# A change to a kernel

A Trainium2 kernel in raw Bass. Each change is traced through the code before it is run; then its result is given, and at the end why.

## The inputs

From the reference program:

~~~python
kernel_name = 'mk_early_fusion_embed_d1_tok_img1024_r4_407cf3'
~~~

The reference program's inputs, by name, type and shape:

~~~text
x: float32 [8, 1, 256, 256]
x_txt: int32 [8, 128]
L0_tok_vector_field: float32 [256, 256, 2]
L0_tok_nabla_w: float32 [2, 1, 3, 3]
L0_tok_div_w: float32 [1, 2, 3, 3]
L0_txt_emb: float32 [8000, 256]
L0_txt_Wq: float32 [4, 256, 256]
L0_txt_Wk: float32 [4, 256, 256]
L0_txt_Wv: float32 [4, 256, 256]
L0_txt_Wc: float32 [4, 256, 256]
L0_txt_W1: float32 [4, 256, 1024]
L0_txt_b1: float32 [4, 1024]
L0_txt_W2: float32 [4, 1024, 256]
L0_txt_b2: float32 [4, 256]
L0_txt_g1: float32 [4, 256]
L0_txt_be1: float32 [4, 256]
L0_txt_g2: float32 [4, 256]
L0_txt_be2: float32 [4, 256]
L0_attn_sink_bias: float32 []
L0_attn_Wq: float32 [256, 256]
L0_attn_bq: float32 [256]
L0_attn_Wk: float32 [64, 256]
L0_attn_bk: float32 [64]
L0_attn_Wv: float32 [64, 256]
L0_attn_bv: float32 [64]
L0_attn_Wo: float32 [256, 256]
L0_attn_bo: float32 [256]
L0_ffn_W_fc: float32 [1024, 256]
L0_ffn_W_proj: float32 [256, 1024]
~~~

## The kernel

This version passes the check below. Parts that the changes do not touch are left out, as marked.

~~~python
from contextlib import ExitStack
import concourse.bass as bass
from concourse import mybir
F32 = mybir.dt.float32
BF16 = mybir.dt.bfloat16
I32 = mybir.dt.int32
U32 = mybir.dt.uint32
ALU = mybir.AluOpType
ACT = mybir.ActivationFunctionType
AX = mybir.AxisListType
P = 128
B, IMG = 8, 256
D, KC = 256, 2
SEQ = 128
VOCAB = 8000
LAYERS, TH, TKD, M = 4, 16, 16, 1024
MC = M // P
TOK = IMG + SEQ
TT = TOK // P
WIN, FH, FKV, HD = 64, 8, 2, 32
EPS = 1e-5
ITERS = 10
PAIRS = B // 2
RPP = IMG // 64
SLOTS = 2 * ITERS
HALF = 8
MASKED = -65536.0
STEPS = 5
SCALE_T = float(TKD) ** -0.5
SCALE_F = float(HD) ** -0.5
ORDER = [("A", 0), ("A", 1), ("F", 0), ("A", 2), ("F", 1), ("A", 3), ("F", 2), ("F", 3)]
def build(nc, d, out):
    with ExitStack() as ctx:
        def sb(name, shape, dt=F32):
            return ctx.enter_context(nc.sbuf_tensor(name, shape, dt))
        def ps(name, shape, dt=F32):
            return ctx.enter_context(nc.psum_tensor(name, shape, dt))
        def sem(name):
            return ctx.enter_context(nc.semaphore(name))
        filtered = nc.dram_tensor("filtered", (2, B, IMG, IMG), F32, kind="Internal").ap()
        ident = sb("ident", [P, P])
# ... lines 42 to 44 left out
        edge = sb("edge", [1, P])
        ones = sb("ones", [P, 4 * P])
        mask = sb("mask", [P, 2, 4, P], BF16)
        head_mask = sb("head_mask", [P, 2])
        pow_half = sb("pow_half", [P, 4])
        row_mask = sb("row_mask", [P, 4])
        bq_m = sb("bq_m", [P, KC, 4])
# ... lines 52 to 63 left out
        w_attn = sb("w_attn", [P, KC, 4 * D])
        w1 = sb("w1", [P, KC, M])
        w2 = sb("w2", [P, MC, D])
        vecs = sb("vecs", [P, 5, D])
        b1 = sb("b1", [P, MC])
        hT = sb("hT", [P, KC, D])
        qm = sb("qm", [P, 2, KC, D])
        kT = sb("kT", [P, KC, D])
        v = sb("v", [P, 2, TH, TKD + 1])
        prob = sb("prob", [P, 2, HALF, P])
        probT = sb("probT", [P, HALF, P])
        neg_max = sb("neg_max", [P, 2, HALF])
        rden = sb("rden", [P, TH])
        attn = sb("attn", [P, 2, D])
        attnT = sb("attnT", [P, KC, D])
        hidT = sb("hidT", [P, MC, D])
        stats = sb("stats", [P, TT, 6])
# ... lines 81 to 101 left out
        bo_f = sb("bo_f", [P, D])
        sink = sb("sink", [P, 1])
        x = sb("x", [P, 2, TT, D])
        xn = sb("xn", [P, TT, D])
        xnT = sb("xnT", [P, KC, WIN + TOK])
        kT_f = sb("kT_f", [P, FKV, WIN + TOK])
        v_f = sb("v_f", [P, 2 * TT, FKV, HD + 1])
        sink_e = sb("sink_e", [P, 2, FH])
        rmax = sb("rmax", [P, 2, FH])
        den = sb("den", [P, FH])
        rden_f = sb("rden_f", [P, FH])
        attn_f = sb("attn_f", [P, TT, D])
        attnT_f = sb("attnT_f", [P, KC, TOK])
        xn2 = sb("xn2", [P, 2, TT, D])
        xn2T = sb("xn2T", [P, KC, TOK])
        hid_f = o_all[:, :, :, :].rearrange("p a r c -> p (a r c)")[:, 0:MC * TOK].rearrange("p (m t) -> p m t", m=MC)
        qz = f3[:, :, :, :].rearrange("p a r c -> p (a r c)")[:, 0:4 * KC * TOK].rearrange("p (r c t) -> p r c t", r=4, c=KC)
        spare = vf[:, :, :, :].rearrange("p a r c -> p (a r c)")
# ... lines 120 to 127 left out
        rows2 = lambda t: t.rearrange("p (r c) -> p r c", r=2)
        hid_flat = hidT[:].rearrange("p m n -> p (m n)")
        gen_vf = [rows2(hid_flat[:, 512 * k:512 * k + 512]) for k in range(2)]
        gen_q, gen_t = rows2(hid_flat[:, 1024:1536]), rows2(hid_flat[:, 1536:2048])
        qm_flat = qm[:].rearrange("p a c n -> p (a c n)")
        gen_g = [rows2(qm_flat[:, 512 * k:512 * k + 512]) for k in range(2)]
        probT_flat = probT[:].rearrange("p h k -> p (h k)")
        gen_o, gen_w = rows2(probT_flat[:, 0:512]), rows2(probT_flat[:, 512:1024])
        halo = ps("halo", [P, 2, IMG])
        ps_s = [ps(f"ps_s{i}", [P, HALF, P]) for i in range(2)]
        ps_t = ps("ps_t", [P, 2, 512])
        ps_m = ps("ps_m", [P, 512])
        s_flat = [t[:, :, :].rearrange("p h k -> p (h k)") for t in ps_s]
        quad = [s_flat[0][:, 0:512], s_flat[0][:, 512:1024], s_flat[1][:, 0:512], s_flat[1][:, 512:1024]]
# ... lines 142 to 144 left out
        names = [
            "l_vec", "l_attn", "l_w1", "l_w2", "l_bc", "l_tok", "l_img", "l_fus", "st_img", "st_out", "g_emb",
            "l_taps",
            "c_pool", "c_scaled", "c_idx", "c_general",
            "pe_hT", "pe_q", "pe_k", "pe_v", "pe_s", "pe_pT", "pe_o", "pe_oT", "pe_wc", "pe_h1T", "pe_ff1", "pe_ff2",
            "act_hT", "act_q", "act_k", "act_v", "act_exp", "act_pT", "act_oT", "act_h1T", "act_ff1",
            "dve_max", "dve_attn", "dve_wc", "dve_ln1", "dve_ff2", "h_ready", "dve_stat", "pool_rstd", "pool_eps",
            "pe_halo", "act_tanh", "act_img", "dve_flux", "dve_div",
            "f_xt", "f_xnT_ps", "f_xnT", "f_q_ps", "f_q", "f_k_ps", "f_k", "f_v_ps", "f_v", "f_s", "f_max", "f_exp", "f_sink",
# ... lines 154 to 159 left out
        s = {n: sem(n) for n in names}
        l_x = [sem(f"l_x{j}") for j in range(2)]
        block = ctx.enter_context(nc.Block())
        def head_of(g, hh):
            return 8 * (hh // 2 % 2) + 2 * (2 * g + hh // 4) + hh % 2
        @block.sync
        def _(sp):
            sp.dma_start(taps[:, 0:18], d["nabla_w"].partition_broadcast(P)).then_inc(s["l_taps"], 16)
# ... lines 168 to 242 left out
        def _(pool):
            c = 0
            def const(ins):
                nonlocal c
                ins.then_inc(s["c_pool"], 1)
                c += 1
                pool.wait_ge(s["c_pool"], c)
            const(pool.memset(ones[:], 1.0))
            const(pool.memset(mask[:], 0.0))
            const(pool.affine_select(out=ident[:], in_=ones[:, 0:P], compare_op=ALU.is_equal, fill=0.0, base=0, pattern=[[-1, P]], channel_multiplier=1))
            const(pool.tensor_copy(ident_h[:], ident[:]))
            const(pool.affine_select(out=up_shift[:], in_=ones[:, 0:P], compare_op=ALU.is_equal, fill=0.0, base=-1, pattern=[[-1, P]], channel_multiplier=1))
            const(pool.affine_select(out=down_shift[:], in_=ones[:, 0:P], compare_op=ALU.is_equal, fill=0.0, base=1, pattern=[[-1, P]], channel_multiplier=1))
            const(pool.memset(up_shift[:, 63:64], 0.0))
            const(pool.memset(down_shift[:, 64:65], 0.0))
            const(pool.memset(edge[:], 0.0))
            const(pool.memset(edge[:, 63:64], -1.0))
            const(pool.memset(edge[:, 127:128], -1.0))
            const(pool.memset(pow_half[:], -0.5))
            const(pool.memset(eps_c[:], EPS))
            for first in range(2):
                for half in range(2):
                    m = mask[64 * half:64 * half + 64, first]
                    const(pool.affine_select(out=m, in_=m, compare_op=ALU.is_gt, fill=MASKED, base=0, pattern=[[0, 4], [1, P]], channel_multiplier=-1))
                    const(pool.affine_select(out=m, in_=m, compare_op=ALU.is_ge, fill=MASKED, base=WIN, pattern=[[0, 4], [-1, P]], channel_multiplier=1))
                    if first and half == 0:
                        const(pool.affine_select(out=m, in_=m, compare_op=ALU.is_ge, fill=MASKED, base=-WIN, pattern=[[0, 4], [1, P]], channel_multiplier=0))
            for t in (v[:, :, :, TKD:], v_f[:, :, :, HD:]):
                const(pool.memset(t, 1.0))
            for t in (xnT[:, :, 0:WIN], kT_f[:, :, 0:WIN], p0[:, :, 0:1]):
                const(pool.memset(t, 0.0))
            const(pool.memset(u[:, :, IMG:], -1.0))
            pool.wait_ge(s["c_idx"], 1)
            for b in range(B):
                pool.indirect_dma_start(h[:, b, :], None, d["emb"], bass.IndirectOffsetOnAxis(ap=tok_idx[:, b:b + 1], axis=0)).then_inc(s["g_emb"], 16)
            with pool.Fori(0, 2 * LAYERS * PAIRS) as n:
                pool.wait_ge(s["dve_stat"], n + 1)
                pool.tensor_tensor(var_eps[:, 0:2], mv[:, 0:2, 1], eps_c[:, 0:2], ALU.add).then_inc(s["pool_eps"], 1)
                pool.wait_ge(s["pool_eps"], n + 1)
                pool.tensor_tensor(rstd[:, 0:2], var_eps[:, 0:2], pow_half[:, 0:2], ALU.pow).then_inc(s["pool_rstd"], 1)
            with pool.Fori(0, 2 * B) as n:
                pool.wait_ge(s["f_stat"], n + 1)
                pool.tensor_tensor(var_eps[:], mv[:, :, 1], eps_c[:, 0:TT], ALU.add).then_inc(s["f_eps"], 1)
                pool.wait_ge(s["f_eps"], n + 1)
                pool.tensor_tensor(rstd[:], var_eps[:], pow_half[:, 0:TT], ALU.pow).then_inc(s["f_rstd"], 1)
        N_CONST = 13 + 9 + 2 + 3 + 1
        @block.tensor
        def _(pe_):
            mm, tr = pe_.matmul, pe_.transpose
            def filter_slot(l, k):
                if k % 2 == 0:
                    pe_.wait_ge(s["act_tanh"], ITERS * l + k // 2 + 1)
                    mm(halo[:, 0], up_shift[:], u[:, 0, 0:IMG], start=True, stop=False)
                    mm(halo[:, 0], edge[:], ones[0:1, 0:IMG], start=False, stop=True).then_inc(s["pe_halo"], 1)
                else:
                    pe_.wait_ge(s["dve_flux"], ITERS * l + k // 2 + 1)
                    mm(halo[:, 1], down_shift[:], p1[:, RPP - 1], start=True, stop=True).then_inc(s["pe_halo"], 1)
            def scores(l, i, n):
                t, g = n // 2, n % 2
                if n == 0:
                    pe_.wait_ge(s["act_q"], 4 * l + i + 1)
                    pe_.wait_ge(s["act_k"], 4 * l + i + 1)
                    pe_.wait_ge(s["act_v"], 4 * l + i + 1)
                for hh in (0, 4, 1, 5, 2, 6, 3, 7):
                    r, c, odd = 32 * (2 * g + hh // 4), hh // 2 % 2, hh % 2
                    last = mm(ps_s[g][:, hh], qm[r:r + 32, odd, c, P * t:P * t + P], kT[r:r + 32, c, P * t:P * t + P], start=True, stop=True)
                last.then_inc(s["pe_s"], 1)
            def turn_probs(l, i, n, done):
                pe_.wait_ge(s["act_exp"], 16 * l + 4 * i + n + 1)
                if n == 0:
                    pe_.wait_ge(s["dve_ff2"], 4 * l + done + 1)
                    pe_.wait_ge(s["dve_wc"], 4 * l + i + 1)
                for hh in range(HALF):
                    last = tr(t_heads[:, hh], prob[:, n % 2, hh], ident[:])
                last.then_inc(s["pe_pT"], 1)
            def attend(l, i, n):
                t, g = n // 2, n % 2
                pe_.wait_ge(s["act_pT"], 16 * l + 4 * i + n + 1)
                if n == 2:
                    pe_.wait_ge(s["dve_attn"], 8 * l + 2 * i + 1)
                for hh in range(HALF):
                    head = head_of(g, hh)
                    last = mm(ps_m[:, 17 * head:17 * head + 17], probT[:, hh], v[:, t, head], start=True, stop=True)
                if g == 1:
                    last.then_inc(s["pe_o"], 1)
            def part_a(l, i, done, slot):
                pe_.wait_ge(s["h_ready"], 4 * l + i + 1)
                pe_.wait_ge(s["l_attn"], 16 * l + 16)
                for t in range(2):
                    for c in range(KC):
                        last = tr(ps_m[:, D * c + P * t:D * c + P * t + P], h[:, 2 * i + t, P * c:P * c + P], ident[:])
                last.then_inc(s["pe_hT"], 1)
                pe_.wait_ge(s["act_hT"], 4 * l + i + 1)
                for w, dst, done_s in ((0, quad[0], s["pe_q"]), (1, quad[1], s["pe_k"])):
                    for m in range(KC):
                        for c in range(KC):
                            last = mm(dst[:, D * m:D * m + D], w_attn[:, c, D * w + P * m:D * w + P * m + P], hT[:, c], start=(c == 0), stop=(c == KC - 1))
                    last.then_inc(done_s, 1)
                for t in range(2):
                    for c in range(KC):
                        last = mm(quad[2][:, D * t:D * t + D], hT[:, c, P * t:P * t + P], w_attn[:, c, 2 * D:3 * D], start=(c == 0), stop=(c == KC - 1))
                last.then_inc(s["pe_v"], 1)
                scores(l, i, 0)
                scores(l, i, 1)
                filter_slot(l, slot)
                turn_probs(l, i, 0, done)
                attend(l, i, 0)
                scores(l, i, 2)
                filter_slot(l, slot + 1)
                turn_probs(l, i, 1, done)
                attend(l, i, 1)
                scores(l, i, 3)
                filter_slot(l, slot + 2)
                turn_probs(l, i, 2, done)
                attend(l, i, 2)
                turn_probs(l, i, 3, done)
                attend(l, i, 3)
                filter_slot(l, slot + 3)
                pe_.wait_ge(s["dve_attn"], 8 * l + 2 * i + 2)
                for t in range(2):
                    for c in range(KC):
                        last = tr(ps_m[:, D * c + P * t:D * c + P * t + P], attn[:, t, P * c:P * c + P], ident[:])
                last.then_inc(s["pe_oT"], 1)
                pe_.wait_ge(s["act_oT"], 4 * l + i + 1)
                for t in range(2):
                    for c in range(KC):
                        last = mm(ps_t[:, 1, D * t:D * t + D], attnT[:, c, P * t:P * t + P], w_attn[:, c, 3 * D:4 * D], start=(c == 0), stop=(c == KC - 1))
                last.then_inc(s["pe_wc"], 1)
            def part_f(l, i, slot):
                pe_.wait_ge(s["dve_ln1"], 4 * l + i + 1)
                for t in range(2):
                    for c in range(KC):
                        last = tr(ps_m[:, D * c + P * t:D * c + P * t + P], h[:, 2 * i + t, P * c:P * c + P], ident[:])
                last.then_inc(s["pe_h1T"], 1)
                pe_.wait_ge(s["act_h1T"], 4 * l + i + 1)
                pe_.wait_ge(s["l_w1"], 16 * l + 16)
                for m in range(MC):
                    for c in range(KC):
                        last = mm(quad[m // 2][:, D * (m % 2):D * (m % 2) + D], w1[:, c, P * m:P * m + P], hT[:, c], start=(c == 0), stop=(c == KC - 1))
                    if m % 2:
                        last.then_inc(s["pe_ff1"], 1)
                pe_.wait_ge(s["l_w2"], 16 * l + 16)
                pe_.wait_ge(s["dve_ff2"], 4 * l + i + 1)
                for t in range(2):
                    for m in range(MC):
                        if t == 0 and m % 2 == 0:
                            pe_.wait_ge(s["act_ff1"], 16 * l + 4 * i + m // 2 + 1)
                        last = mm(ps_t[:, 0, D * t:D * t + D], hidT[:, m, P * t:P * t + P], w2[:, m], start=(m == 0), stop=(m == MC - 1))
                last.then_inc(s["pe_ff2"], 1)
                filter_slot(l, slot)
            pe_.wait_ge(s["c_pool"], N_CONST)
            with pe_.Fori(0, LAYERS) as l:
                slot = done = 0
                for what, i in ORDER:
                    if what == "A":
                        part_a(l, i, done, slot)
                        slot += 4
                    else:
                        part_f(l, i, slot)
                        slot += 1
                        done += 1
            def tile_scores(n, t):
                bank = ps_s[t % 2]
                if t == 2:
                    pe_.wait_ge(s["f_exp"], TT * n + 1)
                m = mask[:, 1 if t == 0 else 0].rearrange("p a k -> p (a k)")
                for hb in range(2):
                    flat = bank[:, 4 * hb:4 * hb + 4].rearrange("p h k -> p (h k)")
                    mm(flat, ident_h[:], m, start=True, stop=False, skip_group_check=True)
                    for hh in range(4 * hb, 4 * hb + 4):
                        r, c = hh % 4, hh // 4
                        for half in range(2):
                            at = P * t + WIN * half
                            last = mm(bank[WIN * half:WIN * half + WIN, hh], qz[:, r, c, at:at + WIN], kT_f[:, c, at:at + P],
                                      start=False, stop=(hh % 4 == 3), skip_group_check=True)
                last.then_inc(s["f_s"], 1)
# ... lines 419 to 504 left out
        def _(act):
            A = act.activation
            pending = []
            def flush():
                while pending:
                    pending.pop(0)()
            def filter_slot(l, k):
                if k % 2 == 0:
                    return
                def later():
                    act.wait_ge(s["dve_div"], ITERS * l + k // 2 + 1)
                    if k < SLOTS - 1:
                        A(u[:, :, 0:IMG], fa, ACT.Tanh).then_inc(s["act_tanh"], 1)
                    else:
                        act.wait_ge(s["st_img"], 16 * l + 16)
                        A(f_out[:], fa, ACT.Copy, scale=2.0).then_inc(s["act_img"], 1)
                pending.append(later)
            def exps(l, i, n):
                act.wait_ge(s["dve_max"], 16 * l + 4 * i + n + 1)
                for hh in range(HALF):
                    last = A(prob[:, n % 2, hh], ps_s[n % 2][:, hh], ACT.Exp, bias=neg_max[:, n % 2, hh:hh + 1])
                last.then_inc(s["act_exp"], 1)
            def probs_out(l, i, n):
                act.wait_ge(s["pe_pT"], 16 * l + 4 * i + n + 1)
                A(probT[:].rearrange("p h k -> p (h k)"), t_flat, ACT.Copy).then_inc(s["act_pT"], 1)
            def part_a(l, i, slot):
                n = 4 * l + i + 1
                act.wait_ge(s["pe_hT"], n)
                A(hT[:].rearrange("p c n -> p (c n)"), ps_m[:], ACT.Copy).then_inc(s["act_hT"], 1)
                act.wait_ge(s["pe_q"], n)
                for odd in range(2):
                    last = A(qm[:, odd].rearrange("p c n -> p (c n)"), quad[0], ACT.Copy, scale=head_mask[:, odd:odd + 1])
                last.then_inc(s["act_q"], 1)
                act.wait_ge(s["pe_k"], n)
                A(kT[:].rearrange("p c n -> p (c n)"), quad[1], ACT.Copy).then_inc(s["act_k"], 1)
                act.wait_ge(s["pe_v"], n)
                for t in range(2):
                    last = A(v[:, t, :, 0:TKD], quad[2][:, D * t:D * t + D].rearrange("p (h k) -> p h k", h=TH), ACT.Copy)
                last.then_inc(s["act_v"], 1)
                flush()
                exps(l, i, 0)
                exps(l, i, 1)
                filter_slot(l, slot)
                probs_out(l, i, 0)
                flush()
                exps(l, i, 2)
                filter_slot(l, slot + 1)
                probs_out(l, i, 1)
                flush()
                exps(l, i, 3)
                filter_slot(l, slot + 2)
                probs_out(l, i, 2)
                probs_out(l, i, 3)
                flush()
                filter_slot(l, slot + 3)
                act.wait_ge(s["pe_oT"], n)
                A(attnT[:].rearrange("p c n -> p (c n)"), ps_m[:], ACT.Copy).then_inc(s["act_oT"], 1)
            def part_f(l, i, slot):
                n = 4 * l + i + 1
                act.wait_ge(s["l_bc"], 16 * l + 16)
                act.wait_ge(s["pe_h1T"], n)
                A(hT[:].rearrange("p c n -> p (c n)"), ps_m[:], ACT.Copy).then_inc(s["act_h1T"], 1)
                for m in range(MC):
                    if m % 2 == 0:
                        act.wait_ge(s["pe_ff1"], 16 * l + 4 * i + m // 2 + 1)
                    last = A(hidT[:, m], quad[m // 2][:, D * (m % 2):D * (m % 2) + D], ACT.Relu, bias=b1[:, m:m + 1])
                    if m % 2:
                        last.then_inc(s["act_ff1"], 1)
                flush()
                filter_slot(l, slot)
            act.wait_ge(s["c_general"], 1)
            with act.If(act.value_load(general[0:1, 0:1], min_val=0, max_val=1) > 0):
                own = gen_u[:, 1:3, 1:IMG + 1]
                def sigmoid(src, count):
                    act.wait_ge(s["gen_u_done"], count)
                    A(own, src, ACT.Tanh).then_inc(s["gen_tanh"], 1)
                    act.wait_ge(s["gen_tanh"], count)
                    A(own, own, ACT.Copy, scale=0.5, bias=0.5).then_inc(s["gen_u_done"], 1)
# ... lines 583 to 590 left out
                act.wait_ge(s["gen_st"], 16 * B)
            act.wait_ge(s["c_pool"], N_CONST)
            act.wait_ge(s["l_img"], 16 * 8)
            act.wait_ge(s["c_scaled"], 3)
            with act.Fori(0, LAYERS) as l:
                A(u[:, :, 0:IMG], o_all[:, bass.ds(l, 1)].rearrange("p a r c -> p (a r) c"), ACT.Tanh).then_inc(s["act_tanh"], 1)
                slot = 0
                for what, i in ORDER:
                    if what == "A":
                        part_a(l, i, slot)
                        slot += 4
                    else:
                        part_f(l, i, slot)
                        slot += 1
                flush()
            def tile_exps(n, t):
                act.wait_ge(s["f_max"], TT * n + t + 1)
                for hh in range(FH):
                    last = A(prob[:, t % 2, hh], ps_s[t % 2][:, hh], ACT.Exp, bias=neg_max[:, t % 2, hh:hh + 1])
                last.then_inc(s["f_exp"], 1)
                A(sink_e[:, t % 2], neg_max[:, t % 2], ACT.Exp, bias=sink[:]).then_inc(s["f_sink"], 1)
# ... lines 612 to 647 left out
        def _(dve):
            chain = [0]
            def tick(ins):
                chain[0] += 1
                ins.then_inc(s["chain"], 1)
                return chain[0]
            def link(ins):
                dve.wait_ge(s["chain"], tick(ins))
            def restart():
                dve.wait_ge(s["chain"], chain[0])
                dve.sem_clear(s["chain"])
                chain[0] = 0
# ... lines 660 to 678 left out
            with dve.If(dve.value_load(general[0:1, 0:1], min_val=0, max_val=1) > 0):
# ... lines 680 to 694 left out
                with dve.Fori(0, B) as b:
# ... lines 696 to 714 left out
                    dve.wait_ge(s["gen_u_done"], (ITERS + 1) * (b + 1) + 1)
                    ts(gen_w, gen_w, 2.0, None, ALU.mult).then_inc(s["gen_out"], 1)
                    dve.wait_ge(s["gen_st"], 16 * b + 16)
                    dve.sem_inc(s["gen_free"], 1)
            dve.wait_ge(s["l_img"], 16 * 8)
            link(ts(vq[:], vf[:], 0.25, None, ALU.mult))
            dve.wait_ge(s["c_pool"], N_CONST)
            for odd in range(2):
                hm = ident[:, :].rearrange("p (g o r) -> p g o r", o=2, r=TKD)[:, :, odd]
                tick(dve.tensor_reduce(head_mask[:, odd:odd + 1], hm, AX.XY, ALU.add))
            for r in range(4):
                tick(dve.tensor_reduce(row_mask[:, r:r + 1], ident[:, 32 * r:32 * r + 32], AX.X, ALU.add))
            dve.wait_ge(s["chain"], chain[0])
            link(ts(row_mask[:], row_mask[:], SCALE_F, None, ALU.mult))
            ts(head_mask[:], head_mask[:], SCALE_T, None, ALU.mult).then_inc(s["c_scaled"], 1)
            dve.wait_ge(s["l_fus"], 16 * 11)
            for m in range(KC):
                ts(bq_m[:, m], row_mask[:], bq_f[:, m:m + 1], None, ALU.mult).then_inc(s["c_scaled"], 1)
            dve.wait_ge(s["g_emb"], 16 * B)
            tt(h[:], h[:], pe[:].unsqueeze(1).to_broadcast([P, B, D]), ALU.add).then_inc(s["h_ready"], 4)
            dve.wait_ge(s["h_ready"], 4)
            def flux(l, k):
# ... lines 737 to 756 left out
            def filter_slot(l, k):
                if k % 2 == 0:
                    flux(l, k)
                else:
                    divergence(l, k)
            def head_max(l, i, n):
                dve.wait_ge(s["pe_s"], 16 * l + 4 * i + n + 1)
                link(dve.tensor_reduce(rmax[:, n % 2], ps_s[n % 2][:], AX.X, ALU.max))
                ts(neg_max[:, n % 2], rmax[:, n % 2], -1.0, None, ALU.mult).then_inc(s["dve_max"], 1)
            def normalise(l, i, t):
                dve.wait_ge(s["pe_o"], 8 * l + 2 * i + t + 1)
                o = ps_m[:, 0:17 * TH].rearrange("p (h k) -> p h k", h=TH)
                link(dve.reciprocal(rden[:].unsqueeze(2), o[:, :, TKD:]))
                tt(attn[:, t].rearrange("p (h k) -> p h k", h=TH), o[:, :, 0:TKD], rden[:].unsqueeze(2).to_broadcast([P, TH, TKD]), ALU.mult).then_inc(s["dve_attn"], 1)
            def moments(src, n, done):
                for t in range(n):
                    tick(dve.bn_stats(stats[:, t], src[:, t]))
                dve.wait_ge(s["chain"], chain[0])
                for t in range(n):
                    last = dve.bn_aggr(mv[:, t], stats[:, t])
                    tick(last) if t < n - 1 else last.then_inc(done, 1)
            def text_residual(n, i, ps_in, add, freed):
                hp = h[:, 2 * i:2 * i + 2]
                wide = lambda r: vecs[:, r].unsqueeze(1).to_broadcast([P, 2, D])
                tt(hp, ps_in.rearrange("p (t n) -> p t n", t=2), hp, ALU.add).then_inc(freed, 1)
                dve.wait_ge(freed, n + 1)
                if add is not None:
                    link(tt(hp, hp, wide(add), ALU.add))
                return hp, wide
            def finish_norm(l, i, order, hp, wide, gain, bias, done):
                moments(hp, 2, s["dve_stat"])
                dve.wait_ge(s["dve_stat"], 8 * l + order)
                dve.wait_ge(s["pool_rstd"], 8 * l + order)
                for t in range(2):
                    tick(ts(hp[:, t], hp[:, t], mv[:, t, 0:1], rstd[:, t:t + 1], ALU.subtract, ALU.mult))
                dve.wait_ge(s["chain"], chain[0])
                link(tt(hp, hp, wide(gain), ALU.mult))
                tt(hp, hp, wide(bias), ALU.add).then_inc(done, 1)
            restart()
            with dve.Fori(0, LAYERS) as l:
                link(dve.memset(q_st, 0.0))
                slot = order = 0
                for what, i in ORDER:
                    n = 4 * l + i + 1
                    order += 1
                    if what == "A":
                        head_max(l, i, 0)
                        head_max(l, i, 1)
                        filter_slot(l, slot)
                        head_max(l, i, 2)
                        filter_slot(l, slot + 1)
                        normalise(l, i, 0)
                        head_max(l, i, 3)
                        filter_slot(l, slot + 2)
                        normalise(l, i, 1)
                        filter_slot(l, slot + 3)
                        slot += 4
                        dve.wait_ge(s["l_vec"], 16 * l + 16)
                        dve.wait_ge(s["pe_wc"], n)
                        hp, wide = text_residual(n, i, ps_t[:, 1], None, s["dve_wc"])
                        finish_norm(l, i, order, hp, wide, 0, 1, s["dve_ln1"])
                    else:
                        filter_slot(l, slot)
                        slot += 1
                        dve.wait_ge(s["pe_ff2"], n)
                        dve.wait_ge(s["dve_ln1"], n)
                        hp, wide = text_residual(n, i, ps_t[:, 0], 2, s["dve_ff2"])
                        finish_norm(l, i, order, hp, wide, 3, 4, s["h_ready"])
                restart()
            def joined_norm(n, src, dst, count, done):
                moments(src, TT, s["f_stat"])
                dve.wait_ge(s["f_stat"], count)
                dve.wait_ge(s["f_rstd"], count)
                for t in range(TT):
                    last = ts(dst[:, t], src[:, t], mv[:, t, 0:1], rstd[:, t:t + 1], ALU.subtract, ALU.mult)
                    tick(last) if t < TT - 1 else last.then_inc(done, 1)
# ... lines 833 to 890 left out
def kernel(**inputs):
# ... lines 892 to 895 left out
    I = {k: np.asarray(v) for k, v in inputs.items()}
# ... lines 897 to 905 left out
    arrays = {
# ... lines 907 to 925 left out
        "bk_f": np.tile(a["bk"].reshape(FKV, HD), (1, 4)).T,
# ... lines 927 to 932 left out
    for name, arr in arrays.items():
        arr = np.ascontiguousarray(arr)
        feeds["in_" + name] = arr
        d[name] = nc.dram_tensor("in_" + name, arr.shape, _mybir.dt.from_np(arr.dtype), kind="ExternalInput").ap()
    out = nc.dram_tensor("out", (B, TOK, D), F32, kind="ExternalOutput").ap()
# ... lines 938 to 941 left out
~~~

## The check

Each version is built for the chip and then run in the instruction-level simulator with its race detector on. The run must end, and the outputs must be finite and agree with the reference within bounds. A version can fail by a data race, a semaphore race, a deadlock, NaN or inf, wrong values, a read of memory that it has not written, or a refusal by the build. The simulator fills memory that was never written with NaN and refuses most reads of bytes that still belong to an earlier tile.

## Change 1, to the kernel above

~~~diff
--- before.py
+++ after.py
@@ -29,6 +29,7 @@
 SCALE_T = float(TKD) ** -0.5
 SCALE_F = float(HD) ** -0.5
 ORDER = [("A", 0), ("A", 1), ("F", 0), ("A", 2), ("F", 1), ("A", 3), ("F", 2), ("F", 3)]
+SLOTS_IN = {"A": 3, "F": 2}
 def build(nc, d, out):
     with ExitStack() as ctx:
         def sb(name, shape, dt=F32):
@@ -45,7 +46,8 @@
         edge = sb("edge", [1, P])
         ones = sb("ones", [P, 4 * P])
         mask = sb("mask", [P, 2, 4, P], BF16)
-        head_mask = sb("head_mask", [P, 2])
+        head_mask = sb("head_mask", [P, HALF])
+        ones_pad = sb("ones_pad", [P, 2, 2 * TKD])
         pow_half = sb("pow_half", [P, 4])
         row_mask = sb("row_mask", [P, 4])
         bq_m = sb("bq_m", [P, KC, 4])
@@ -67,14 +69,14 @@
         vecs = sb("vecs", [P, 5, D])
         b1 = sb("b1", [P, MC])
         hT = sb("hT", [P, KC, D])
-        qm = sb("qm", [P, 2, KC, D])
-        kT = sb("kT", [P, KC, D])
-        v = sb("v", [P, 2, TH, TKD + 1])
+        qT = sb("qT", [P, KC, D])
+        km_all = sb("km", [P, KC * 2 * HALF * P])
+        km = km_all[:].rearrange("p (g t h k) -> p g t h k", g=KC, t=2, h=HALF)
+        v = sb("v", [P, 2, TH, 2 * TKD])
         prob = sb("prob", [P, 2, HALF, P])
         probT = sb("probT", [P, HALF, P])
         neg_max = sb("neg_max", [P, 2, HALF])
-        rden = sb("rden", [P, TH])
-        attn = sb("attn", [P, 2, D])
+        rden = sb("rden", [P, KC, P])
         attnT = sb("attnT", [P, KC, D])
         hidT = sb("hidT", [P, MC, D])
         stats = sb("stats", [P, TT, 6])
@@ -102,7 +104,11 @@
         bo_f = sb("bo_f", [P, D])
         sink = sb("sink", [P, 1])
         x = sb("x", [P, 2, TT, D])
-        xn = sb("xn", [P, TT, D])
+        km_as = lambda k: km_all[:, k * TT * D:(k + 1) * TT * D]
+        xn = km_as(0).rearrange("p (t n) -> p t n", t=TT)
+        attn_f = km_as(1).rearrange("p (t n) -> p t n", t=TT)
+        attnT_f = km_as(2).rearrange("p (c n) -> p c n", c=KC)
+        xn2T = km_as(3).rearrange("p (c n) -> p c n", c=KC)
         xnT = sb("xnT", [P, KC, WIN + TOK])
         kT_f = sb("kT_f", [P, FKV, WIN + TOK])
         v_f = sb("v_f", [P, 2 * TT, FKV, HD + 1])
@@ -110,10 +116,7 @@
         rmax = sb("rmax", [P, 2, FH])
         den = sb("den", [P, FH])
         rden_f = sb("rden_f", [P, FH])
-        attn_f = sb("attn_f", [P, TT, D])
-        attnT_f = sb("attnT_f", [P, KC, TOK])
         xn2 = sb("xn2", [P, 2, TT, D])
-        xn2T = sb("xn2T", [P, KC, TOK])
         hid_f = o_all[:, :, :, :].rearrange("p a r c -> p (a r c)")[:, 0:MC * TOK].rearrange("p (m t) -> p m t", m=MC)
         qz = f3[:, :, :, :].rearrange("p a r c -> p (a r c)")[:, 0:4 * KC * TOK].rearrange("p (r c t) -> p r c t", r=4, c=KC)
         spare = vf[:, :, :, :].rearrange("p a r c -> p (a r c)")
@@ -129,8 +132,7 @@
         hid_flat = hidT[:].rearrange("p m n -> p (m n)")
         gen_vf = [rows2(hid_flat[:, 512 * k:512 * k + 512]) for k in range(2)]
         gen_q, gen_t = rows2(hid_flat[:, 1024:1536]), rows2(hid_flat[:, 1536:2048])
-        qm_flat = qm[:].rearrange("p a c n -> p (a c n)")
-        gen_g = [rows2(qm_flat[:, 512 * k:512 * k + 512]) for k in range(2)]
+        gen_g = [rows2(km_all[:, 512 * k:512 * k + 512]) for k in range(2)]
         probT_flat = probT[:].rearrange("p h k -> p (h k)")
         gen_o, gen_w = rows2(probT_flat[:, 0:512]), rows2(probT_flat[:, 512:1024])
         halo = ps("halo", [P, 2, IMG])
@@ -146,8 +148,8 @@
             "l_vec", "l_attn", "l_w1", "l_w2", "l_bc", "l_tok", "l_img", "l_fus", "st_img", "st_out", "g_emb",
             "l_taps",
             "c_pool", "c_scaled", "c_idx", "c_general",
-            "pe_hT", "pe_q", "pe_k", "pe_v", "pe_s", "pe_pT", "pe_o", "pe_oT", "pe_wc", "pe_h1T", "pe_ff1", "pe_ff2",
-            "act_hT", "act_q", "act_k", "act_v", "act_exp", "act_pT", "act_oT", "act_h1T", "act_ff1",
+            "pe_hT", "pe_q", "pe_k", "pe_v", "pe_s", "pe_pT", "pe_o", "pe_wc", "pe_ff1", "pe_ff2",
+            "act_hT", "act_q", "act_k", "act_v", "act_exp", "act_pT", "act_ff1",
             "dve_max", "dve_attn", "dve_wc", "dve_ln1", "dve_ff2", "h_ready", "dve_stat", "pool_rstd", "pool_eps",
             "pe_halo", "act_tanh", "act_img", "dve_flux", "dve_div",
             "f_xt", "f_xnT_ps", "f_xnT", "f_q_ps", "f_q", "f_k_ps", "f_k", "f_v_ps", "f_v", "f_s", "f_max", "f_exp", "f_sink",
@@ -160,8 +162,6 @@
         s = {n: sem(n) for n in names}
         l_x = [sem(f"l_x{j}") for j in range(2)]
         block = ctx.enter_context(nc.Block())
-        def head_of(g, hh):
-            return 8 * (hh // 2 % 2) + 2 * (2 * g + hh // 4) + hh % 2
         @block.sync
         def _(sp):
             sp.dma_start(taps[:, 0:18], d["nabla_w"].partition_broadcast(P)).then_inc(s["l_taps"], 16)
@@ -267,8 +267,11 @@
                     const(pool.affine_select(out=m, in_=m, compare_op=ALU.is_ge, fill=MASKED, base=WIN, pattern=[[0, 4], [-1, P]], channel_multiplier=1))
                     if first and half == 0:
                         const(pool.affine_select(out=m, in_=m, compare_op=ALU.is_ge, fill=MASKED, base=-WIN, pattern=[[0, 4], [1, P]], channel_multiplier=0))
-            for t in (v[:, :, :, TKD:], v_f[:, :, :, HD:]):
-                const(pool.memset(t, 1.0))
+            const(pool.memset(v_f[:, :, :, HD:], 1.0))
+            const(pool.memset(v[:], 0.0))
+            const(pool.memset(ones_pad[:], 0.0))
+            for o in range(2):
+                const(pool.memset(ones_pad[:, o, TKD * o:TKD * o + TKD], 1.0))
             for t in (xnT[:, :, 0:WIN], kT_f[:, :, 0:WIN], p0[:, :, 0:1]):
                 const(pool.memset(t, 0.0))
             const(pool.memset(u[:, :, IMG:], -1.0))
@@ -285,7 +288,7 @@
                 pool.tensor_tensor(var_eps[:], mv[:, :, 1], eps_c[:, 0:TT], ALU.add).then_inc(s["f_eps"], 1)
                 pool.wait_ge(s["f_eps"], n + 1)
                 pool.tensor_tensor(rstd[:], var_eps[:], pow_half[:, 0:TT], ALU.pow).then_inc(s["f_rstd"], 1)
-        N_CONST = 13 + 9 + 2 + 3 + 1
+        N_CONST = 13 + 9 + 5 + 3 + 1
         @block.tensor
         def _(pe_):
             mm, tr = pe_.matmul, pe_.transpose
@@ -297,15 +300,24 @@
                 else:
                     pe_.wait_ge(s["dve_flux"], ITERS * l + k // 2 + 1)
                     mm(halo[:, 1], down_shift[:], p1[:, RPP - 1], start=True, stop=True).then_inc(s["pe_halo"], 1)
+            def turn_h(l, place, bank):
+                what, i = ORDER[place]
+                pe_.wait_ge(s["h_ready"] if what == "A" else s["dve_ln1"], 4 * l + i + 1)
+                for t in range(2):
+                    for c in range(KC):
+                        last = tr(bank[:, D * c + P * t:D * c + P * t + P], h[:, 2 * i + t, P * c:P * c + P], ident[:])
+                last.then_inc(s["pe_hT"], 1)
             def scores(l, i, n):
                 t, g = n // 2, n % 2
                 if n == 0:
                     pe_.wait_ge(s["act_q"], 4 * l + i + 1)
-                    pe_.wait_ge(s["act_k"], 4 * l + i + 1)
+                if n == 1:
                     pe_.wait_ge(s["act_v"], 4 * l + i + 1)
-                for hh in (0, 4, 1, 5, 2, 6, 3, 7):
-                    r, c, odd = 32 * (2 * g + hh // 4), hh // 2 % 2, hh % 2
-                    last = mm(ps_s[g][:, hh], qm[r:r + 32, odd, c, P * t:P * t + P], kT[r:r + 32, c, P * t:P * t + P], start=True, stop=True)
+                if n < 2:
+                    pe_.wait_ge(s["act_k"], 8 * l + 2 * i + g + 1)
+                for half in range(2):
+                    last = mm(ps_s[g][:, 4 * half:4 * half + 4].rearrange("p h k -> p (h k)"), qT[:, g, P * t:P * t + P],
+                              km[:, g, t, 4 * half:4 * half + 4].rearrange("p h k -> p (h k)"), start=True, stop=True)
                 last.then_inc(s["pe_s"], 1)
             def turn_probs(l, i, n, done):
                 pe_.wait_ge(s["act_exp"], 16 * l + 4 * i + n + 1)
@@ -320,87 +332,88 @@
                 pe_.wait_ge(s["act_pT"], 16 * l + 4 * i + n + 1)
                 if n == 2:
                     pe_.wait_ge(s["dve_attn"], 8 * l + 2 * i + 1)
-                for hh in range(HALF):
-                    head = head_of(g, hh)
-                    last = mm(ps_m[:, 17 * head:17 * head + 17], probT[:, hh], v[:, t, head], start=True, stop=True)
+                for den in range(2):
+                    for o in range(2):
+                        for j in range(4):
+                            hh = 2 * j + o
+                            w = ones_pad[:, o] if den else v[:, t, HALF * g + hh]
+                            last = mm(ps_m[32 * j:32 * j + 32, D * den + P * g:D * den + P * g + P], w, probT[:, hh],
+                                      start=(o == 0), stop=(o == 1), skip_group_check=True)
                 if g == 1:
                     last.then_inc(s["pe_o"], 1)
-            def part_a(l, i, done, slot):
-                pe_.wait_ge(s["h_ready"], 4 * l + i + 1)
-                pe_.wait_ge(s["l_attn"], 16 * l + 16)
+            def project(dst, w, m):
+                for c in range(KC):
+                    last = mm(dst, w_attn[:, c, D * w + P * m:D * w + P * m + P], hT[:, c], start=(c == 0), stop=(c == KC - 1))
+                return last
+            def part_a(l, i, place, done, slot):
+                if i == 0:
+                    pe_.wait_ge(s["l_attn"], 16 * l + 16)
+                pe_.wait_ge(s["act_hT"], 8 * l + place + 1)
+                project(quad[2][:, 0:D], 1, 0).then_inc(s["pe_k"], 1)
+                project(quad[0][:, 0:D], 0, 0)
+                project(quad[0][:, D:2 * D], 0, 1).then_inc(s["pe_q"], 1)
+                filter_slot(l, slot)
+                project(quad[3][:, 0:D], 1, 1).then_inc(s["pe_k"], 1)
                 for t in range(2):
                     for c in range(KC):
-                        last = tr(ps_m[:, D * c + P * t:D * c + P * t + P], h[:, 2 * i + t, P * c:P * c + P], ident[:])
-                last.then_inc(s["pe_hT"], 1)
-                pe_.wait_ge(s["act_hT"], 4 * l + i + 1)
-                for w, dst, done_s in ((0, quad[0], s["pe_q"]), (1, quad[1], s["pe_k"])):
-                    for m in range(KC):
-                        for c in range(KC):
-                            last = mm(dst[:, D * m:D * m + D], w_attn[:, c, D * w + P * m:D * w + P * m + P], hT[:, c], start=(c == 0), stop=(c == KC - 1))
-                    last.then_inc(done_s, 1)
-                for t in range(2):
-                    for c in range(KC):
-                        last = mm(quad[2][:, D * t:D * t + D], hT[:, c, P * t:P * t + P], w_attn[:, c, 2 * D:3 * D], start=(c == 0), stop=(c == KC - 1))
+                        last = mm(quad[1][:, D * t:D * t + D], hT[:, c, P * t:P * t + P], w_attn[:, c, 2 * D:3 * D], start=(c == 0), stop=(c == KC - 1))
                 last.then_inc(s["pe_v"], 1)
+                pe_.wait_ge(s["act_v"], 4 * l + i + 1)
                 scores(l, i, 0)
                 scores(l, i, 1)
-                filter_slot(l, slot)
+                filter_slot(l, slot + 1)
                 turn_probs(l, i, 0, done)
+                scores(l, i, 2)
                 attend(l, i, 0)
-                scores(l, i, 2)
-                filter_slot(l, slot + 1)
                 turn_probs(l, i, 1, done)
+                scores(l, i, 3)
                 attend(l, i, 1)
-                scores(l, i, 3)
+                turn_probs(l, i, 2, done)
                 filter_slot(l, slot + 2)
-                turn_probs(l, i, 2, done)
                 attend(l, i, 2)
                 turn_probs(l, i, 3, done)
+                turn_h(l, place + 1, quad[3])
                 attend(l, i, 3)
-                filter_slot(l, slot + 3)
                 pe_.wait_ge(s["dve_attn"], 8 * l + 2 * i + 2)
-                for t in range(2):
-                    for c in range(KC):
-                        last = tr(ps_m[:, D * c + P * t:D * c + P * t + P], attn[:, t, P * c:P * c + P], ident[:])
-                last.then_inc(s["pe_oT"], 1)
-                pe_.wait_ge(s["act_oT"], 4 * l + i + 1)
                 for t in range(2):
                     for c in range(KC):
                         last = mm(ps_t[:, 1, D * t:D * t + D], attnT[:, c, P * t:P * t + P], w_attn[:, c, 3 * D:4 * D], start=(c == 0), stop=(c == KC - 1))
                 last.then_inc(s["pe_wc"], 1)
-            def part_f(l, i, slot):
-                pe_.wait_ge(s["dve_ln1"], 4 * l + i + 1)
-                for t in range(2):
-                    for c in range(KC):
-                        last = tr(ps_m[:, D * c + P * t:D * c + P * t + P], h[:, 2 * i + t, P * c:P * c + P], ident[:])
-                last.then_inc(s["pe_h1T"], 1)
-                pe_.wait_ge(s["act_h1T"], 4 * l + i + 1)
-                pe_.wait_ge(s["l_w1"], 16 * l + 16)
+            def part_f(l, i, place, slot):
+                pe_.wait_ge(s["act_hT"], 8 * l + place + 1)
+                if i == 0:
+                    pe_.wait_ge(s["l_w1"], 16 * l + 16)
                 for m in range(MC):
+                    if m == 4:
+                        filter_slot(l, slot)
                     for c in range(KC):
                         last = mm(quad[m // 2][:, D * (m % 2):D * (m % 2) + D], w1[:, c, P * m:P * m + P], hT[:, c], start=(c == 0), stop=(c == KC - 1))
                     if m % 2:
                         last.then_inc(s["pe_ff1"], 1)
-                pe_.wait_ge(s["l_w2"], 16 * l + 16)
+                if place + 1 < len(ORDER):
+                    turn_h(l, place + 1, ps_m)
+                if i == 0:
+                    pe_.wait_ge(s["l_w2"], 16 * l + 16)
                 pe_.wait_ge(s["dve_ff2"], 4 * l + i + 1)
                 for t in range(2):
+                    if t:
+                        filter_slot(l, slot + 1)
                     for m in range(MC):
                         if t == 0 and m % 2 == 0:
                             pe_.wait_ge(s["act_ff1"], 16 * l + 4 * i + m // 2 + 1)
                         last = mm(ps_t[:, 0, D * t:D * t + D], hidT[:, m, P * t:P * t + P], w2[:, m], start=(m == 0), stop=(m == MC - 1))
                 last.then_inc(s["pe_ff2"], 1)
-                filter_slot(l, slot)
             pe_.wait_ge(s["c_pool"], N_CONST)
             with pe_.Fori(0, LAYERS) as l:
+                turn_h(l, 0, ps_m)
                 slot = done = 0
-                for what, i in ORDER:
+                for place, (what, i) in enumerate(ORDER):
                     if what == "A":
-                        part_a(l, i, done, slot)
-                        slot += 4
+                        part_a(l, i, place, done, slot)
                     else:
-                        part_f(l, i, slot)
-                        slot += 1
+                        part_f(l, i, place, slot)
                         done += 1
+                    slot += SLOTS_IN[what]
             def tile_scores(n, t):
                 bank = ps_s[t % 2]
                 if t == 2:
@@ -527,51 +540,57 @@
             def probs_out(l, i, n):
                 act.wait_ge(s["pe_pT"], 16 * l + 4 * i + n + 1)
                 A(probT[:].rearrange("p h k -> p (h k)"), t_flat, ACT.Copy).then_inc(s["act_pT"], 1)
-            def part_a(l, i, slot):
+            def h_out(l, place, bank):
+                act.wait_ge(s["pe_hT"], 8 * l + place + 1)
+                A(hT[:].rearrange("p c n -> p (c n)"), bank, ACT.Copy).then_inc(s["act_hT"], 1)
+            def keys_out(l, i, g):
+                act.wait_ge(s["pe_k"], 8 * l + 2 * i + g + 1)
+                for hh in range(HALF):
+                    last = A(km[:, g, :, hh], quad[2 + g][:, 0:D].rearrange("p (t k) -> p t k", t=2), ACT.Copy, scale=head_mask[:, hh:hh + 1])
+                last.then_inc(s["act_k"], 1)
+            def part_a(l, i, place, slot):
                 n = 4 * l + i + 1
-                act.wait_ge(s["pe_hT"], n)
-                A(hT[:].rearrange("p c n -> p (c n)"), ps_m[:], ACT.Copy).then_inc(s["act_hT"], 1)
+                keys_out(l, i, 0)
                 act.wait_ge(s["pe_q"], n)
-                for odd in range(2):
-                    last = A(qm[:, odd].rearrange("p c n -> p (c n)"), quad[0], ACT.Copy, scale=head_mask[:, odd:odd + 1])
-                last.then_inc(s["act_q"], 1)
-                act.wait_ge(s["pe_k"], n)
-                A(kT[:].rearrange("p c n -> p (c n)"), quad[1], ACT.Copy).then_inc(s["act_k"], 1)
+                A(qT[:].rearrange("p c n -> p (c n)"), quad[0], ACT.Copy, scale=SCALE_T).then_inc(s["act_q"], 1)
                 act.wait_ge(s["pe_v"], n)
                 for t in range(2):
-                    last = A(v[:, t, :, 0:TKD], quad[2][:, D * t:D * t + D].rearrange("p (h k) -> p h k", h=TH), ACT.Copy)
+                    src = quad[1][:, D * t:D * t + D].rearrange("p (j o k) -> p j o k", o=2, k=TKD)
+                    dst = v[:, t].rearrange("p (j o) k -> p j o k", o=2)
+                    for o in range(2):
+                        last = A(dst[:, :, o, TKD * o:TKD * o + TKD], src[:, :, o], ACT.Copy)
                 last.then_inc(s["act_v"], 1)
+                keys_out(l, i, 1)
+                filter_slot(l, slot)
                 flush()
                 exps(l, i, 0)
                 exps(l, i, 1)
-                filter_slot(l, slot)
                 probs_out(l, i, 0)
+                filter_slot(l, slot + 1)
                 flush()
                 exps(l, i, 2)
-                filter_slot(l, slot + 1)
                 probs_out(l, i, 1)
-                flush()
                 exps(l, i, 3)
-                filter_slot(l, slot + 2)
                 probs_out(l, i, 2)
                 probs_out(l, i, 3)
+                h_out(l, place + 1, quad[3])
+                filter_slot(l, slot + 2)
                 flush()
-                filter_slot(l, slot + 3)
-                act.wait_ge(s["pe_oT"], n)
-                A(attnT[:].rearrange("p c n -> p (c n)"), ps_m[:], ACT.Copy).then_inc(s["act_oT"], 1)
-            def part_f(l, i, slot):
-                n = 4 * l + i + 1
+            def part_f(l, i, place, slot):
                 act.wait_ge(s["l_bc"], 16 * l + 16)
-                act.wait_ge(s["pe_h1T"], n)
-                A(hT[:].rearrange("p c n -> p (c n)"), ps_m[:], ACT.Copy).then_inc(s["act_h1T"], 1)
                 for m in range(MC):
+                    if m == 4:
+                        flush()
                     if m % 2 == 0:
                         act.wait_ge(s["pe_ff1"], 16 * l + 4 * i + m // 2 + 1)
                     last = A(hidT[:, m], quad[m // 2][:, D * (m % 2):D * (m % 2) + D], ACT.Relu, bias=b1[:, m:m + 1])
                     if m % 2:
                         last.then_inc(s["act_ff1"], 1)
+                filter_slot(l, slot)
                 flush()
-                filter_slot(l, slot)
+                if place + 1 < len(ORDER):
+                    h_out(l, place + 1, ps_m[:])
+                filter_slot(l, slot + 1)
             act.wait_ge(s["c_general"], 1)
             with act.If(act.value_load(general[0:1, 0:1], min_val=0, max_val=1) > 0):
                 own = gen_u[:, 1:3, 1:IMG + 1]
@@ -594,14 +613,11 @@
             act.wait_ge(s["c_scaled"], 3)
             with act.Fori(0, LAYERS) as l:
                 A(u[:, :, 0:IMG], o_all[:, bass.ds(l, 1)].rearrange("p a r c -> p (a r) c"), ACT.Tanh).then_inc(s["act_tanh"], 1)
+                h_out(l, 0, ps_m[:])
                 slot = 0
-                for what, i in ORDER:
-                    if what == "A":
-                        part_a(l, i, slot)
-                        slot += 4
-                    else:
-                        part_f(l, i, slot)
-                        slot += 1
+                for place, (what, i) in enumerate(ORDER):
+                    (part_a if what == "A" else part_f)(l, i, place, slot)
+                    slot += SLOTS_IN[what]
                 flush()
             def tile_exps(n, t):
                 act.wait_ge(s["f_max"], TT * n + t + 1)
@@ -719,14 +735,13 @@
             dve.wait_ge(s["l_img"], 16 * 8)
             link(ts(vq[:], vf[:], 0.25, None, ALU.mult))
             dve.wait_ge(s["c_pool"], N_CONST)
-            for odd in range(2):
-                hm = ident[:, :].rearrange("p (g o r) -> p g o r", o=2, r=TKD)[:, :, odd]
-                tick(dve.tensor_reduce(head_mask[:, odd:odd + 1], hm, AX.XY, ALU.add))
+            for hh in range(HALF):
+                tick(dve.tensor_reduce(head_mask[:, hh:hh + 1], ident[:, TKD * hh:TKD * hh + TKD], AX.X, ALU.add))
             for r in range(4):
                 tick(dve.tensor_reduce(row_mask[:, r:r + 1], ident[:, 32 * r:32 * r + 32], AX.X, ALU.add))
             dve.wait_ge(s["chain"], chain[0])
-            link(ts(row_mask[:], row_mask[:], SCALE_F, None, ALU.mult))
-            ts(head_mask[:], head_mask[:], SCALE_T, None, ALU.mult).then_inc(s["c_scaled"], 1)
+            ts(row_mask[:], row_mask[:], SCALE_F, None, ALU.mult).then_inc(s["c_scaled"], 1)
+            dve.wait_ge(s["c_scaled"], 1)
             dve.wait_ge(s["l_fus"], 16 * 11)
             for m in range(KC):
                 ts(bq_m[:, m], row_mask[:], bq_f[:, m:m + 1], None, ALU.mult).then_inc(s["c_scaled"], 1)
@@ -765,9 +780,9 @@
                 ts(neg_max[:, n % 2], rmax[:, n % 2], -1.0, None, ALU.mult).then_inc(s["dve_max"], 1)
             def normalise(l, i, t):
                 dve.wait_ge(s["pe_o"], 8 * l + 2 * i + t + 1)
-                o = ps_m[:, 0:17 * TH].rearrange("p (h k) -> p h k", h=TH)
-                link(dve.reciprocal(rden[:].unsqueeze(2), o[:, :, TKD:]))
-                tt(attn[:, t].rearrange("p (h k) -> p h k", h=TH), o[:, :, 0:TKD], rden[:].unsqueeze(2).to_broadcast([P, TH, TKD]), ALU.mult).then_inc(s["dve_attn"], 1)
+                nums, dens = (ps_m[:, D * k:D * k + D].rearrange("p (c n) -> p c n", c=KC) for k in range(2))
+                link(dve.reciprocal(rden[:], dens))
+                tt(attnT[:, :, P * t:P * t + P], nums, rden[:], ALU.mult).then_inc(s["dve_attn"], 1)
             def moments(src, n, done):
                 for t in range(n):
                     tick(dve.bn_stats(stats[:, t], src[:, t]))
@@ -800,28 +815,27 @@
                     n = 4 * l + i + 1
                     order += 1
                     if what == "A":
+                        filter_slot(l, slot)
                         head_max(l, i, 0)
                         head_max(l, i, 1)
-                        filter_slot(l, slot)
+                        filter_slot(l, slot + 1)
                         head_max(l, i, 2)
-                        filter_slot(l, slot + 1)
+                        head_max(l, i, 3)
                         normalise(l, i, 0)
-                        head_max(l, i, 3)
                         filter_slot(l, slot + 2)
                         normalise(l, i, 1)
-                        filter_slot(l, slot + 3)
-                        slot += 4
                         dve.wait_ge(s["l_vec"], 16 * l + 16)
                         dve.wait_ge(s["pe_wc"], n)
                         hp, wide = text_residual(n, i, ps_t[:, 1], None, s["dve_wc"])
                         finish_norm(l, i, order, hp, wide, 0, 1, s["dve_ln1"])
                     else:
                         filter_slot(l, slot)
-                        slot += 1
+                        filter_slot(l, slot + 1)
                         dve.wait_ge(s["pe_ff2"], n)
                         dve.wait_ge(s["dve_ln1"], n)
                         hp, wide = text_residual(n, i, ps_t[:, 0], 2, s["dve_ff2"])
                         finish_norm(l, i, order, hp, wide, 3, 4, s["h_ready"])
+                    slot += SLOTS_IN[what]
                 restart()
             def joined_norm(n, src, dst, count, done):
                 moments(src, TT, s["f_stat"])
~~~

### Trace

1. The diff in order.
- `SLOTS_IN` gives an A part 3 filter slots and an F part 2.
- `head_mask` becomes [P,8]; `ones_pad`, `qT`, `km_all` are new; `v` is padded to 32 columns per head; `rden` becomes [P,2,128]; `qm`, `attn` go.
- `xn`, `attn_f`, `attnT_f`, `xn2T` and `gen_g` become views of `km_all`.
- Semaphores `pe_oT`, `pe_h1T`, `act_oT`, `act_h1T` go; `pe_k`/`act_k` and `pe_hT`/`act_hT` now count 8 per layer.
- Pool memsets and `N_CONST` change.
- PE: `turn_h` runs one place ahead; scores use masked keys; `attend` writes transposed output in column tiles of `ps_m`; filter slots move.
- ACT: `h_out`, `keys_out`, new places for `filter_slot` and `flush`.
- DVE: masks, `normalise` into `attnT`, new slot order.

2. Constants. The new memsets are `v_f`, `v`, `ones_pad` and two blocks of ones, which is 5, matching 13+9+5+3+1. Slots: 4·3 + 4·2 = 20 = `SLOTS`. `head_mask` is reduced on DVE before the `chain` wait, which precedes the three `c_scaled` increments that ACT awaits. These close.

3. Views and space. `km_all` has 2·2·8·128 = 4096 floats; the four views use 4·768 = 3072, in bounds. Removed tensors come to 22728 bytes and added ones to 23840, a growth of 1112 bytes; the total cannot be formed from the printed lines. DVE reaches its first `xn` write after the layer loop, whose last `pe_ff2` wait follows every `km` read on PE.

4. Attention arithmetic. Does the padded `v` land on the right channel? Head 8g+2j+o writes partitions 32j+16o onward, columns `P * g`, which is channel 128g+16hh. Denominators use `ones_pad[:, o]` in columns 256 and up. In each quadrant `start=(o == 0)` is followed by o=1 on the same columns before the next start. The Trainium skill's PSUM page says such a start clears bits, not data, over bank × written quadrants; finished groups therefore keep their values.

5. PSUM reuse. Is anything overwritten early?
- k0 goes to `quad[2]`, q to `quad[0]`, v to `quad[1]`, k1 to `quad[3]`.
- `scores(0)` overwrites quads 0 and 1 after `act_q` and the added `act_v` wait. `scores(1)` overwrites quads 2 and 3 after `act_k` reaches 8l+2i+2.
- `turn_h` into `quad[3]` follows `turn_probs(3)`, which waits on the last `act_exp`.
- `ps_m` is rewritten after `act_hT`, or after `dve_attn` between tiles.

These close by printed waits.

6. Filter slots by place: place 0 A0 has 0,1,2; place 1 A1 has 3,4,5; place 2 F0 has 6,7; place 3 A2 has 8,9,10. The bodies of `flux` and `divergence` are left out. The printed protocol is that PE's even slot waits for `act_tanh >= ITERS * l + k // 2 + 1`, and ACT raises it in `later` for odd k, run only by `flush()`.

7. Place 0, l=0. The opening Tanh gives `act_tanh` = 1. PE slot 0 needs 1 and proceeds. PE slot 1 sits after `scores(l, i, 1)`; ACT appends slot 1 after `probs_out(l, i, 0)` and flushes at once, giving 2. PE slot 2, after `turn_probs(l, i, 2, done)`, needs 2. The `exps`/`head_max`/`scores` chain has no back edge here: `scores(2)` follows `turn_probs(0)`, and ACT's `exps(2)` follows `probs_out(0)`.

8. Place 1. PE slot 3 needs only `dve_flux` 2, from DVE's slot 2 in place 0. ACT appends slot 3 after `keys_out(l, i, 1)` and flushes, giving 3. PE slot 4 comes after `scores(1)` and needs 3, met. ACT appends slot 5 after `h_out` and flushes, giving 4.

9. Place 2, F0. PE slot 6 at `if m == 4:` needs 4, met. PE slot 7 lies between the t=0 and t=1 groups and needs `dve_flux` 4 from DVE's slot 6. ACT runs `filter_slot(l, slot)` with 6, which returns; `flush()` with nothing pending; `h_out(l, 3, ps_m[:])`; then `filter_slot(l, slot + 1)` with 7, which appends `later`. No flush follows in `part_f`, so `act_tanh` is still 4 when ACT enters A2.

10. Place 3, A2: which side moves first? PE issues k0, q with `pe_q`, then `filter_slot(l, slot)` with k=8, waiting for `act_tanh >= 0 + 4 + 1 = 5`. Only afterwards in PE's program come k1 and the v projection with `last.then_inc(s["pe_v"], 1)`.
ACT runs `keys_out(l, i, 0)`, copies `qT`, then executes `act.wait_ge(s["pe_v"], n)` with n=3. `pe_v` is 2 after A0 and A1. The `flush()` that would run slot 7's Tanh and make `act_tanh` 5 comes after that wait, after the `v` copies, and after `keys_out(l, i, 1)`, which needs `pe_k` 6, also behind PE's slot 8.

11. Can another increment free it? `act_tanh` is raised in the printed code only by the layer's opening Tanh and by `later`, both on ACT. `pe_v` is raised only in PE's `part_a`. PE waits on ACT and ACT on PE, each before the instruction the other needs. DVE's progress on slot 7 does not matter, because ACT has not reached the wait for it.

12. Why A1 escaped: its first slot, 3, is odd, so PE waits on DVE there. A0's slot 0 is served by the opening Tanh. Only A2, following an F part that leaves an odd slot pending, meets an even slot first. A3 begins at slot 13, odd, but is never reached.

13. Weighing. Masks, padding, column tiles, buffer reuse and aliases close on the printed lines. The left-out lines do not bear on the cycle of step 10, which holds on every schedule in the first layer. No earlier race or wrong access was found. The forecast is a deadlock at A2: PE at slot 8 on `act_tanh`, ACT on `pe_v`.

Verdict before the run: it deadlocks (chance of passing: 3 in 100).

### Result

The version deadlocked.

~~~text
DeadlockException: Deadlock detected!
simulate(): machine quiescent with 52 timeline(s) still parked — deadlock:
  core 0 I-2136: parked on SemWait { wait: SyncWait { sync_type: semaphore, id: 119, ant_name: Some("pe_v"), wait_mode: sem_ge_reg, wait_value: None, wait_reg: Some("Activation_tmp_2131") }, receive_overhead_ns: 8 }
  core 0 I-3084: parked on SemWait { wait: SyncWait { sync_type: semaphore, id: 142, ant_name: Some("pe_halo"), wait_mode: sem_ge_reg, wait_value: None, wait_reg: Some("DVE_tmp_3081") }, receive_overhead_ns: 7 }
[cut]
~~~

## Trying a fix

Step 10 found this fault. I-2136, parked on `pe_v` through `Activation_tmp_2131`, is its ACT side; I-3084, DVE parked on `pe_halo`, is likely flux slot 8 behind it. The message is cut before any PE line. Slot 7's Tanh must be flushed before ACT waits on `pe_v`.

~~~diff
--- before.py
+++ after.py
@@ -554,4 +554,5 @@
                 act.wait_ge(s["pe_q"], n)
                 A(qT[:].rearrange("p c n -> p (c n)"), quad[0], ACT.Copy, scale=SCALE_T).then_inc(s["act_q"], 1)
+                flush()
                 act.wait_ge(s["pe_v"], n)
                 for t in range(2):
~~~

PE's slot 7 and likely DVE's divergence 7 finish without A2's v projection, so the early flush raises `act_tanh` to 5 and PE passes slot 8. Elsewhere this flush finds nothing pending. Slot 12 is served inside F1, slot 17 is flushed at `m == 4` in F3, and the count stays 10 per layer. The main risk is a fault hidden behind A2, in the fusion views of `km_all` or in left-out waits. Chance of passing: 84 in 100.

The patched version passed the check.

The pass confirms that a flush before ACT's `pe_v` wait ends the deadlock and that nothing fatal lay behind it; a chip did not run it. The patch cures the fault, and gives up only the chance to copy A2's v and second keys ahead of slot 7's Tanh. The cause's "must be flushed before ACT waits on `pe_v`" is too strong: PE could issue slot 8 after the v and k1 projections instead. "likely flux slot 8 behind it" and "likely DVE's divergence 7" rested on left-out lines.

## Why change 1 failed

The rule comes from the code: each engine runs its stream in order, so no wait may stand before an increment that the other engine needs to satisfy it. Before the change PE issued an A part's first slot after the q, k and v projections and `scores(l, i, 1)`, so `pe_v` never lay behind it. A chip would hang too (not run): the Trainium skill's page on debugging hangs lists unsatisfiable semaphore waits as a cause.

The trace in hindsight. The forecast was right, and steps 9 to 11 decided it.

Step 12 is false in "Only A2, following an F part that leaves an odd slot pending, meets an even slot first". F3 does so too: F2 leaves slot 17 pending and F3 opens with slot 18. There ACT's `flush()` at `if m == 4:` averts a cycle, since the only increments of F3 that ACT needs before it are the first two of `pe_ff1`, which PE issues before slot 18.

Step 3 on the first `xn` write, and steps 7 to 9 where they take DVE's `flux` and `divergence` to raise `dve_flux` and `dve_div`, rested on left-out lines. The patched version differs from the failing one by one `flush()`, so the check raised no objection to the masks, column tiles and aliases.

To carry over. When deferred work in one engine's queue raises a semaphore, and slots are renumbered or moved between program parts, list for each slot where the producer actually flushes it and which waits precede that flush, then check that the consumer's wait does not come before the increments those waits need.
